# A change to a kernel

A Trainium2 kernel in Tile for eight cores. Each change is traced through the code before it is run; then its result is given, and at the end why.

## The inputs

From the reference program:

~~~python
kernel_name = 'mk_decoder_postln_d1_seqx_r4_542f23'
~~~

The reference program's inputs, by name, type and shape, before any split over the cores:

~~~text
x: bfloat16 [8, 512, 256]
ctx_1024: bfloat16 [8, 512, 256]
L0_attn_Wqkv: bfloat16 [256, 768]
L0_attn_Wout: bfloat16 [256, 256]
L0_xattn_w_q: bfloat16 [256, 256]
L0_xattn_b_q: bfloat16 [256]
L0_xattn_w_k: bfloat16 [256, 256]
L0_xattn_b_k: bfloat16 [256]
L0_xattn_w_v: bfloat16 [256, 256]
L0_xattn_b_v: bfloat16 [256]
L0_xattn_w_o: bfloat16 [256, 256]
L0_xattn_b_o: bfloat16 [256]
L0_ffn_gate_w: bfloat16 [8, 256]
L0_ffn_we_gate: bfloat16 [8, 256, 256]
L0_ffn_we_up: bfloat16 [8, 256, 256]
L0_ffn_we_down: bfloat16 [8, 256, 256]
L0_ffn_ws_gate: bfloat16 [512, 256]
L0_ffn_ws_up: bfloat16 [512, 256]
L0_ffn_ws_down: bfloat16 [256, 512]
~~~

## The kernel

This version passes the check below.

~~~python
import numpy as np
import ml_dtypes
import concourse.bass as bass
from concourse import mybir
BF = mybir.dt.bfloat16
F32 = mybir.dt.float32
U32 = mybir.dt.uint32
ALU = mybir.AluOpType
ACTF = mybir.ActivationFunctionType
AX = mybir.AxisListType
T = 512
D = 256
H = 16
HD = 16
E = 8
LIMIT = 60.0
CAP = 1280
NB = 4
EPS = 1e-5
def input_shard_spec():
    s = ("core_a", "core_b", "hbm")
    return {
        "x": (s, None, None),
        "ctx_1024": (s, None, None),
        "L0_ffn_we_gate": (s, None, None),
        "L0_ffn_we_up": (s, None, None),
        "L0_ffn_we_down": (s, None, None),
    }
def _consts():
    bf = ml_dtypes.bfloat16
    inv_freq = 1.0 / 10000.0 ** (np.arange(0, HD, 2, dtype=np.float32) / HD)
    freqs = np.arange(T, dtype=np.float32)[:, None] * inv_freq[None, :]
    emb = np.concatenate([freqs, freqs], -1)
    cos = np.tile(np.cos(emb).T, (8, 1))
    sin = np.tile(np.sin(emb).T, (8, 1))
    p = np.arange(128)
    hm = (p[:, None] // HD == np.arange(8)[None, :])
    ident = np.eye(128)
    upper = (p[:, None] < p[None, :])
    mask = np.repeat((p[:, None] % 64 // HD == np.arange(4)[None, :])[:, :, None], 128, 2).reshape(128, 512)
    cb = np.concatenate([ident, upper, np.ones((128, 128)), hm, cos, sin, mask], 1).astype(bf)
    iota = np.tile(np.arange(8, dtype=np.float32), (128, 1))
    cf = np.concatenate([np.eye(128), iota, hm], 1).astype(np.float32)
    r = np.arange(8)
    prior = np.tile((r[None, :] < r[:, None]).astype(np.float32)[:, None, :], (1, 128, 1))
    return cb, cf, prior
class K:
    def evac(self, nc):
        return nc.scalar.copy if self.tail else nc.vector.tensor_copy
def load_all(k, tc, ins):
    nc = tc.nc
    cb, cf, prior = _consts()
    k.cb_d = nc.inline_tensor(cb, name="cst_bf")
    k.cf_d = nc.inline_tensor(cf, name="cst_f32")
    k.prior_d = nc.inline_tensor(prior, name="cst_prior")
    p = k.pers
    k.x = p.tile([128, 4, D], BF, name="x")
    k.ctx = p.tile([128, 4, D], BF, name="ctx")
    k.ci = p.tile([128, 392], BF, name="ci")
    k.cs = p.tile([128, 1024], BF, name="cs")
    k.mask = p.tile([128, 4, 128], BF, name="mask")
    k.cf = p.tile([128, 144], F32, name="cf")
    k.prior = p.tile([128, 8], F32, name="prior")
    k.wk_ = p.tile([128, 2, D], BF, name="wk_")
    k.wq_ = p.tile([128, 2, D], BF, name="wq_")
    k.wv_ = p.tile([128, 2, D], BF, name="wv_")
    k.wout = p.tile([128, 2, D], BF, name="wout")
    k.xw = p.tile([128, 4, 2, D], BF, name="xw")
    k.bq = p.tile([128, 2], BF, name="bq")
    k.bvo = p.tile([128, 2, D], BF, name="bvo")
    nc.gpsimd.memset(k.bvo[:], 0.0)
    k.gw = p.tile([8, D], BF, name="gw")
    k.wn = p.tile([128, 3, 2, D], BF, name="wn")
    k.wsn = p.tile([128, 2, 4, D], BF, name="wsn")
    k.wsd = p.tile([128, 2, 2, D], BF, name="wsd")
    k.ident, k.upper, k.ones, k.hmb = k.ci[:, 0:128], k.ci[:, 128:256], k.ci[:, 256:384], k.ci[:, 384:392]
    k.cos, k.sin = k.cs[:, 0:512], k.cs[:, 512:1024]
    k.identf, k.iota8, k.hm = k.cf[:, 0:128], k.cf[:, 128:136], k.cf[:, 136:144]
    r2 = lambda a: a.rearrange("(n p) d -> p n d", p=128)
    W = ins["L0_attn_Wqkv"]
    nc.sync.dma_start(out=k.ci[:], in_=k.cb_d[:, 0:392])
    nc.sync.dma_start(out=k.x[:], in_=r2(ins["x"][0]))
    nc.sync.dma_start(out=k.wq_[:], in_=r2(W[:, 0:256]))
    nc.sync.dma_start(out=k.wk_[:], in_=r2(W[:, 256:512]))
    nc.sync.dma_start(out=k.cs[:], in_=k.cb_d[:, 392:1416])
    nc.sync.dma_start(out=k.mask[:], in_=k.cb_d[:, 1416:1928].rearrange("p (h t) -> p h t", h=4))
    nc.sync.dma_start(out=k.cf[:], in_=k.cf_d[:, :])
    nc.sync.dma_start(out=k.wv_[:], in_=r2(W[:, 512:768]))
    for i, n in enumerate(("gate", "up", "down")):
        nc.sync.dma_start(out=k.wn[:, i], in_=r2(ins["L0_ffn_we_" + n][0]))
    nc.sync.dma_start(out=k.wout[:], in_=r2(ins["L0_attn_Wout"]))
    nc.sync.dma_start(out=k.ctx[:], in_=r2(ins["ctx_1024"][0]))
    for i, n in enumerate(("q", "k", "v", "o")):
        nc.sync.dma_start(out=k.xw[:, i], in_=r2(ins["L0_xattn_w_" + n]))
    with nc.allow_non_contiguous_dma(reason="small bias column load"):
        nc.sync.dma_start(out=k.bq[:], in_=ins["L0_xattn_b_q"].rearrange("(n p) -> p n", p=128))
    nc.sync.dma_start(out=k.bvo[0:1, 0], in_=ins["L0_xattn_b_v"].rearrange("(o d) -> o d", o=1))
    nc.sync.dma_start(out=k.bvo[0:1, 1], in_=ins["L0_xattn_b_o"].rearrange("(o d) -> o d", o=1))
    nc.sync.dma_start(out=k.gw[:], in_=ins["L0_ffn_gate_w"][:, :])
    for i, n in enumerate(("gate", "up")):
        nc.sync.dma_start(out=k.wsn[:, i], in_=r2(ins["L0_ffn_ws_" + n]))
    nc.sync.dma_start(out=k.wsd[:], in_=ins["L0_ffn_ws_down"][:, :].rearrange("(n p) (c i) -> p n c i", p=128, c=2))
    pid = nc.sync.partition_id()
    nc.sync.dma_start(out=k.prior[:], in_=k.prior_d[bass.ds(pid, 1), :, :].rearrange("o p r -> p (o r)"))
def transpose_to(k, nc, dst, srcs, evac):
    ps = k.pm.tile([128, len(srcs), 128], BF, name="tp", tag="m")
    for i, s in enumerate(srcs):
        nc.tensor.transpose(ps[:, i], s, k.ident)
    evac(dst, ps[:])
def keep_warm(k, tc, n, pool, w, r):
    nc = tc.nc
    if pool is k.ps:
        o = pool.tile([128, 1024], F32, name="warm_s", tag="s")
    else:
        o = pool.tile([128, H, HD + 1], F32, name="warm_v", tag="pv")[:].rearrange("p h c -> p (h c)")
    c = r.shape[-1]
    for _ in range(n):
        nc.tensor.matmul(o[:, 0:c], lhsT=w, rhs=r, start=True, stop=True)
def input_T(k, tc, dst, src, evs):
    nc = tc.nc
    for d in range(2):
        transpose_to(k, nc, dst[:, d].rearrange("p (n t) -> p n t", t=128),
                     [src[:, n, d * 128:(d + 1) * 128] for n in range(4)], evs[d])
def rotated(k, tc, w, name, eng):
    r = k.pers.tile([128, 2, D], BF, name=name)
    sv = w[:].rearrange("p n (i two) -> p n i two", two=2)
    dv = r[:].rearrange("p n (i two) -> p n i two", two=2)
    eng.tensor_scalar(dv[:, :, :, 0], sv[:, :, :, 1], -1.0, 1.0, ALU.mult, ALU.mult)
    eng.tensor_copy(dv[:, :, :, 1], sv[:, :, :, 0])
    return r
def self_k(k, tc, t, tok):
    nc = tc.nc
    c = slice(t * 128, (t + 1) * 128)
    n = tok.stop - tok.start
    ps = k.pm.tile([128, n], F32, name="qp", tag="m")
    pr = k.pm.tile([128, n], F32, name="qr", tag="m")
    for d in range(2):
        nc.tensor.matmul(ps[:], lhsT=k.wk_[:, d, c], rhs=k.xT[:, d, tok], start=(d == 0), stop=(d == 1))
    for d in range(2):
        nc.tensor.matmul(pr[:], lhsT=k.wkr[:, d, c], rhs=k.xT[:, d, tok], start=(d == 0), stop=(d == 1))
    a = k.wk.tile([128, n], BF, name=f"ra{n}")
    b = k.wk.tile([128, n], BF, name=f"rb{n}")
    nc.vector.tensor_tensor(a[:], ps[:], k.cos[:, tok], ALU.mult)
    nc.vector.tensor_tensor(b[:], pr[:], k.sin[:, tok], ALU.mult)
    nc.vector.tensor_tensor(k.sK[:, t, tok], a[:], b[:], ALU.add)
def mask_q(k, tc, q, qm, ts=(0, 1)):
    for t in ts:
        tc.nc.vector.tensor_tensor(qm[:, t], q[:, t].unsqueeze(1).to_broadcast([128, 4, 128]), k.mask[:], ALU.mult)
def self_q_part(k, tc, b, q, qm, ts):
    nc = tc.nc
    tok = slice(b * 128, (b + 1) * 128)
    n = len(ts)
    ps = k.pm.tile([128, 2, n, 128], F32, name="sq", tag="m")
    for i, w in enumerate((k.wq_, k.wqr)):
        for j, t in enumerate(ts):
            for d in range(2):
                nc.tensor.matmul(ps[:, i, j], lhsT=w[:, d, t * 128:(t + 1) * 128], rhs=k.xT[:, d, tok], start=(d == 0), stop=(d == 1))
    a = k.wk.tile([128, n, 128], BF, name=f"qa{n}")
    c = k.wk.tile([128, n, 128], BF, name=f"qb{n}")
    nc.vector.tensor_tensor(a[:], ps[:, 0], k.cos[:, tok].unsqueeze(1).to_broadcast([128, n, 128]), ALU.mult)
    nc.vector.tensor_tensor(c[:], ps[:, 1], k.sin[:, tok].unsqueeze(1).to_broadcast([128, n, 128]), ALU.mult)
    nc.vector.tensor_tensor(q[:, ts[0]:ts[-1] + 1], a[:], c[:], ALU.add)
    mask_q(k, tc, q, qm, ts)
def self_q(k, tc, b):
    q = k.qp.tile([128, 2, 128], BF, name="q")
    qm = k.qp.tile([128, 2, 4, 128], BF, name="qm")
    self_q_part(k, tc, b, q, qm, (0, 1))
    return q, qm
def vproj_half(k, tc, va, half, srcT, w, bias, ev):
    nc = tc.nc
    ps = k.pm.tile([128, 2, D], F32, name="vps", tag="m")
    for j in range(2):
        n = half * 2 + j
        for d in range(2):
            nc.tensor.matmul(ps[:, j], lhsT=srcT[:, d, n * 128:(n + 1) * 128], rhs=w(d), start=(d == 0), stop=(d == 1 and bias is None))
        if bias is not None:
            nc.tensor.matmul(ps[:, j], lhsT=k.ones, rhs=bias, start=False, stop=True)
    ev(va[:, half * 2:half * 2 + 2, :, 0:HD], ps[:].rearrange("p j (h c) -> p j h c", c=HD))
def cross_w(k, tc, i, ev):
    transpose_to(k, tc.nc, k.xwT[:, i].rearrange("p a (b c) -> p (a b) c", c=128),
                 [k.xw[:, i, b, a * 128:(a + 1) * 128] for a in range(2) for b in range(2)], ev)
def cross_k(k, tc, t, ev):
    nc = tc.nc
    ps = k.pm.tile([128, T], F32, name="xk", tag="m")
    for d in range(2):
        nc.tensor.matmul(ps[:], lhsT=k.xwT[:, 1, d, t * 128:(t + 1) * 128], rhs=k.cT[:, d], start=(d == 0), stop=(d == 1))
    ev(k.xK[:, t], ps[:])
def cross_q(k, tc, x1T):
    nc = tc.nc
    ps = k.pm.tile([128, 2, 128], F32, name="xq", tag="m")
    for t in range(2):
        for d in range(2):
            nc.tensor.matmul(ps[:, t], lhsT=k.xwT[:, 0, d, t * 128:(t + 1) * 128], rhs=x1T[:, d], start=(d == 0), stop=(d == 1))
    q = k.qp.tile([128, 2, 128], BF, name="xq_")
    nc.vector.tensor_tensor(q[:], ps[:], k.bqf[:].unsqueeze(2).to_broadcast([128, 2, 128]), ALU.add)
    qm = k.qp.tile([128, 2, 4, 128], BF, name="xqm", bufs=3)
    mask_q(k, tc, q, qm)
    return q, qm
def gate_w(k, tc):
    nc = tc.nc
    ps = k.pm.tile([128, 2, 8], BF, name="gps", tag="m")
    for d in range(2):
        nc.tensor.transpose(ps[:, d], k.gw[:, d * 128:(d + 1) * 128], k.ident[0:8, 0:8])
    nc.vector.tensor_copy(k.gwT[:], ps[:])
def shared_w(k, tc, e, m):
    nc = tc.nc
    blk = (lambda a, b: k.wsn[:, m, e * 2 + b, a * 128:(a + 1) * 128]) if m < 2 else (
        lambda a, b: k.wsd[:, b, e, a * 128:(a + 1) * 128])
    ev = nc.vector.tensor_copy if m < 2 else (lambda o, i: nc.vector.tensor_scalar(o, i, 0.5, None, ALU.mult))
    transpose_to(k, nc, k.wsT[:, e, m].rearrange("p a (b c) -> p (a b) c", c=128),
                 [blk(a, b) for a in range(2) for b in range(2)], ev)
def weight(k, e, m, a):
    if e >= 8:
        return k.wsT[:, e - 8, m, a]
    o = (m * 2 + a) * D
    return k.wT[:, e, o:o + D]
def norms(k, tc, src, n, dst):
    nc = tc.nc
    sq = k.wk.tile([128, 2, n * 128], BF, name=f"nsq{n}")
    nc.gpsimd.tensor_tensor(sq[:], src, src, ALU.mult)
    yield 0.0, 6
    ps = k.pm.tile([128, 16, n], F32, name="nps", tag="m")
    for t in range(2):
        for j in range(n):
            nc.tensor.matmul(ps[:, t * 8:(t + 1) * 8, j], lhsT=sq[:, t, j * 128:(j + 1) * 128], rhs=k.hmb, start=True, stop=True)
    nc.vector.tensor_reduce(dst, ps[:], AX.X, ALU.max)
    yield 0.05 * n, 0
def bound(k, tc):
    nc = tc.nc
    nq = k.sm.tile([128, 2, 2, 16], F32, name="nq")
    nc.vector.tensor_reduce(nq[:, 0], k.nq[:].rearrange("p f b h -> p f h b"), AX.X, ALU.max)
    nc.vector.tensor_copy(nq[:, 1], k.nk[:])
    yield 0.0, 1
    ps = k.pm.tile([32, 2, 128], F32, name="bps", tag="m")
    for i in range(2):
        nc.tensor.transpose(ps[:, i], nq[:, i].rearrange("p f h -> p (f h)"), k.identf)
    mx = k.sm.tile([32, 2], F32, name="bmx")
    nc.vector.tensor_reduce(mx[:], ps[:], AX.X, ALU.max)
    pr = k.sm.tile([32, 1], F32, name="bpr")
    nc.vector.tensor_tensor(pr[:], mx[:, 0:1], mx[:, 1:2], ALU.mult)
    nc.vector.tensor_scalar(k.safe[:], pr[:], (4.0 * LIMIT) ** 2, None, ALU.is_le)
    yield 0.3, 0
class Phase:
    def __init__(self, k, tc, Km, VA, q):
        self.k, self.tc, self.Km, self.VA, self.q = k, tc, Km, VA, q
        self.s, self.pt, self.pv = {}, {}, {}
    def qk(self, b, u):
        k, nc = self.k, self.tc.nc
        t, kt = u // 4, u % 4
        s = k.ps.tile([128, 2, 4, 128], F32, name="s", tag="s")
        for g in range(2):
            r = slice(64 * g, 64 * g + 64)
            nc.tensor.matmul(s[:, g].rearrange("p h q -> p (h q)"), lhsT=self.Km[r, t, kt * 128:(kt + 1) * 128],
                             rhs=self.q[b][r, t].rearrange("p h q -> p (h q)"), start=True, stop=True, tile_position=(64 * g, 0))
        self.s[b, u] = s
    def exp(self, b, u):
        k, nc = self.k, self.tc.nc
        pt = k.pp.tile([128, 2, 4, 128], BF, name="pt")
        nc.scalar.activation(pt[:], self.s.pop((b, u))[:], ACTF.Exp, scale=0.25)
        self.pt[b, u] = pt
    def idle(self, b, n):
        k, nc = self.k, self.tc.nc
        for _ in range(n):
            nc.tensor.matmul(self.pv[b][:, 0:8].rearrange("p h c -> p (h c)"), lhsT=k.wz[:, 0:128], rhs=k.wz[:, 0:8 * (HD + 1)], start=False, stop=False)
    def av(self, b, u):
        k, nc = self.k, self.tc.nc
        if u == 0:
            self.pv[b] = k.pv.tile([128, H, HD + 1], F32, name="pv", tag="pv")
        pt, t, kt = self.pt.pop((b, u)), u // 4, u % 4
        for hh in range(8):
            h = t * 8 + hh
            nc.tensor.matmul(self.pv[b][:, h], lhsT=pt[:, hh // 4, hh % 4], rhs=self.VA[:, kt, h], start=(u + hh == 0), stop=(u == 7 and hh == 7))
def normalise(k, tc, pv):
    nc = tc.nc
    rc = k.sm.tile([128, H], F32, name="rc")
    nc.vector.reciprocal(rc[:], pv[:, :, HD])
    att = k.wk.tile([128, D], BF, name="att")
    nc.vector.tensor_tensor(att[:].rearrange("p (h c) -> p h c", c=HD), pv[:, :, 0:HD],
                            rc[:].unsqueeze(2).to_broadcast([128, H, HD]), ALU.mult)
    return att
def safe_attention(k, tc, qm, Km, VA):
    nc = tc.nc
    pv = k.pv.tile([128, H, HD + 1], F32, name="pv", tag="pv")
    for h in range(H):
        s = k.pm.tile([128, T], F32, name="fs", tag="m")
        g = h // 4 % 2
        r = slice(64 * g, 64 * g + 64)
        nc.tensor.matmul(s[:], lhsT=qm[r, h // 8, h % 4], rhs=Km[r, h // 8], start=True, stop=True, tile_position=(64 * g, 0))
        mx = k.sm.tile([128, 1], F32, name="fmx")
        nc.vector.tensor_reduce(mx[:], s[:], AX.X, ALU.max)
        nc.vector.tensor_scalar(mx[:], mx[:], -0.25, None, ALU.mult)
        pr = k.wk.tile([128, 4, 128], BF, name="fp")
        nc.scalar.activation(pr[:].rearrange("p n t -> p (n t)"), s[:], ACTF.Exp, bias=mx[:], scale=0.25)
        pt = k.wk.tile([128, 4, 128], BF, name="fpt")
        transpose_to(k, nc, pt[:], [pr[:, n] for n in range(4)], nc.vector.tensor_copy)
        for kt in range(4):
            nc.tensor.matmul(pv[:, h], lhsT=pt[:, kt], rhs=VA[:, kt, h], start=(kt == 0), stop=(kt == 3))
    return normalise(k, tc, pv)
def layernorm(k, tc, h, out, rs=None):
    nc = tc.nc
    st = k.sm.tile([128, 6], F32, name="st")
    mv = k.sm.tile([128, 2], F32, name="mv")
    nc.vector.bn_stats(st[:], h)
    nc.vector.bn_aggr(mv[:], st[:])
    ve = k.sm.tile([128, 1], F32, name="ve")
    nc.vector.tensor_scalar(ve[:], mv[:, 1:2], EPS, None, ALU.add)
    if rs is None:
        rs = k.sm.tile([128, 1], F32, name="rs")[:]
    nc.gpsimd.tensor_tensor(rs, ve[:], k.mhalf[:], ALU.pow)
    yield 0.0, 3
    nc.vector.tensor_scalar(out, h, mv[:, 0:1], rs, ALU.subtract, ALU.mult)
def post_attn(k, tc, att, w, resid, bias, x1):
    nc = tc.nc
    aT = k.wk.tile([128, 2, 128], BF, name="aT")
    ps = k.pm.tile([128, 2, 128], BF, name="atp", tag="m")
    for d in range(2):
        nc.tensor.transpose(ps[:, d], att[:, d * 128:(d + 1) * 128], k.ident)
    k.evac(nc)(aT[:], ps[:])
    yield 0.15, 1
    po = k.pm.tile([128, D], F32, name="po", tag="m")
    h = k.wk.tile([128, D], F32, name="hres", bufs=3)
    if bias is not None:
        nc.tensor.matmul(po[:], lhsT=k.ones, rhs=bias, start=True, stop=False)
    for d in range(2):
        nc.tensor.matmul(po[:], lhsT=aT[:, d], rhs=w(d), start=(d == 0 and bias is None), stop=(d == 1))
    nc.vector.tensor_tensor(h[:], po[:], resid, ALU.add)
    yield 0.3, 0
    yield from layernorm(k, tc, h[:], x1)
def transpose_f32(k, tc, x1, dsts):
    nc = tc.nc
    ps = k.pm.tile([128, 2, 128], F32, name="xtp", tag="m")
    for d in range(2):
        nc.tensor.transpose(ps[:, d], x1[:, d * 128:(d + 1) * 128], k.identf)
    k.evac(nc)(dsts[0], ps[:])
    for o in dsts[1:]:
        nc.gpsimd.tensor_copy(o, dsts[0])
def route(k, tc, b, x2Tf):
    nc = tc.nc
    lp = k.pm.tile([128, 8], F32, name="lp", tag="m")
    for d in range(2):
        nc.tensor.matmul(lp[:], lhsT=x2Tf[:, d], rhs=k.gwT[:, d], start=(d == 0), stop=(d == 1))
    mx = k.sm.tile([128, 8], F32, name="mx")
    ix = k.sm.tile([128, 8], U32, name="ix")
    nc.vector.max(mx[:], lp[:])
    nc.vector.max_index(ix[:], mx[:], lp[:])
    nc.vector.tensor_tensor(k.sel[:, b], k.iota8.unsqueeze(1).to_broadcast([128, 2, 8]), ix[:, 0:2].unsqueeze(2).to_broadcast([128, 2, 8]), ALU.is_equal)
    return mx
def route_w(k, tc, b, mx):
    nc = tc.nc
    ex = k.sm.tile([128, 8], F32, name="ex")
    nc.vector.tensor_scalar(ex[:], mx[:], mx[:, 0:1], None, ALU.subtract)
    nc.scalar.activation(ex[:], ex[:], ACTF.Tanh, scale=0.5)
    yield 0.1, 1
    z = k.sm.tile([128, 1], F32, name="z")
    om = k.sm.tile([128, 8], F32, name="om")
    nc.vector.tensor_scalar(om[:], ex[:], -1.0, 1.0, ALU.mult, ALU.add)
    nc.vector.reciprocal(om[:], om[:])
    nc.vector.scalar_tensor_tensor(ex[:], ex[:], 1.0, om[:], ALU.add, ALU.mult, accum_out=z[:])
    den = k.sm.tile([128, 1], F32, name="den")
    nc.vector.scalar_tensor_tensor(den[:], z[:], 1e-20, ex[:, 1:2], ALU.mult, ALU.add)
    nc.vector.tensor_tensor(den[:], den[:], ex[:, 0:1], ALU.add)
    nc.vector.reciprocal(den[:], den[:])
    w = k.sm.tile([128, 2], F32, name="w")
    nc.vector.tensor_scalar(w[:], ex[:, 0:2], den[:], 0.5, ALU.mult, ALU.mult)
    w1 = k.sm.tile([128, 8], F32, name="w1")
    nc.vector.tensor_scalar(w1[:], k.sel[:, b, 1], w[:, 1:2], None, ALU.mult)
    nc.vector.scalar_tensor_tensor(k.wts[:, b], k.sel[:, b, 0], w[:, 0:1], w1[:], ALU.mult, ALU.add)
def count_send(k, tc, cc, every, sem):
    nc = tc.nc
    cp = k.pm.tile([128, 9], F32, name="cp", tag="m")
    for m in range(4):
        for j in range(2):
            nc.tensor.matmul(cp[:, 0:8], lhsT=k.ones, rhs=k.sel[:, m, j], start=(m + j == 0), stop=(m + j == 4))
    nc.tensor.matmul(cp[:, 8:9], lhsT=k.ones[0:32, :], rhs=k.safe[:], start=True, stop=True)
    cnt = k.sm.tile([128, 9], F32, name="cnt")
    nc.vector.tensor_copy(cnt[:], cp[:])
    inc = cc.remote_dma_broadcast_einops(every[:], cnt[:], remote_sem=sem, repeat="R p f -> S p R f")
    cc.wait_inc(sem, inc, acquire=[every[:]])
def local_pos(k, tc):
    nc = tc.nc
    cl = k.pm.tile([128, 4, 8], F32, name="cl", tag="m")
    for n in range(4):
        for m in range(n + 1):
            for j in range(2):
                nc.tensor.matmul(cl[:, n], lhsT=k.upper if m == n else k.ones, rhs=k.sel[:, m, j], start=(m + j == 0), stop=(m == n and j == 1))
    loc = k.sm.tile([128, 4, 8], F32, name="loc")
    nc.vector.tensor_copy(loc[:], cl[:])
    return loc
def capacity(k, tc, every, loc, comb):
    nc = tc.nc
    m = k.sm.tile([128, 8, 8], F32, name="cm")
    nc.vector.tensor_tensor(m[:], every[:, :, 0:8], k.prior[:].unsqueeze(2).to_broadcast([128, 8, 8]), ALU.mult)
    off = k.sm.tile([128, 8], F32, name="off")
    nc.vector.tensor_reduce(off[:], m[:].rearrange("p r e -> p e r"), AX.X, ALU.add)
    pos = k.sm.tile([128, 4, 8], F32, name="pos")
    nc.vector.tensor_tensor(pos[:], loc[:], off[:].unsqueeze(1).to_broadcast([128, 4, 8]), ALU.add)
    nc.vector.scalar_tensor_tensor(comb[:], pos[:], float(CAP), k.wts[:], ALU.is_lt, ALU.mult)
PAIRS = ((8, 9), (0, 1), (2, 3), (4, 5), (6, 7))
def moe_pair(k, tc, b, n, x2T, x2, y0, eo):
    yield from moe_stages(k, tc, b, n, x2T, x2, y0, eo)
    k.pairs[b] += 1
def moe_stages(k, tc, b, n, x2T, x2, y0, eo):
    nc = tc.nc
    pr = PAIRS[n]
    act = k.ap.tile([128, 2, 2, 128], BF, name="act")
    s = k.wk.tile([128, 2, 2, 128], F32, name="sil", bufs=3)
    s2 = k.wk.tile([128, 2, 2, 128], BF, name="sil2")
    f = lambda a: a.rearrange("p j i t -> p (j i t)")
    u = None
    def up(m, ps):
        for j, e in enumerate(pr):
            for it in range(2):
                for d in range(2):
                    nc.tensor.matmul(ps[:, j, it], lhsT=weight(k, e, m, d)[:, it * 128:(it + 1) * 128], rhs=x2T[:, d], start=(d == 0), stop=(d == 1))
    if k.tail:
        gu = k.ps.tile([128, 2, 2, 2, 128], F32, name="gu", tag="s")
        g, u = gu[:, 0], gu[:, 1]
    else:
        g = k.pm.tile([128, 2, 2, 128], F32, name="g", tag="m")[:]
    up(0, g)
    yield 0.5, 1
    if u is None:
        u = k.pm.tile([128, 2, 2, 128], F32, name="u", tag="m")[:]
    up(1, u)
    if k.exps_done:
        nc.scalar.activation(f(s2[:]), f(g), ACTF.Silu)
        nc.vector.scalar_tensor_tensor(f(act[:]), f(s2[:]), 2.0, f(u), ALU.mult, ALU.mult)
    else:
        nc.scalar.activation(f(s[:]), f(g), ACTF.Tanh, scale=0.5)
        nc.vector.scalar_tensor_tensor(f(s2[:]), f(s[:]), 1.0, f(g), ALU.add, ALU.mult)
        if k.tail:
            us = k.wk.tile([128, 2, 2, 128], BF, name="us")
            nc.scalar.copy(f(us[:]), f(u))
            u = us[:]
        nc.vector.tensor_tensor(f(act[:]), f(u), f(s2[:]), ALU.mult)
    yield 0.5, 2
    if n == 0:
        y = k.pm.tile([128, D], F32, name="y", tag="m")
        for j in range(2):
            for it in range(2):
                nc.tensor.matmul(y[:], lhsT=act[:, j, it], rhs=weight(k, 8 + j, 2, it), start=(j == 0 and it == 0), stop=(j == 1 and it == 1))
        nc.vector.tensor_tensor(y0, y[:], x2, ALU.add)
        yield 0.5, 0
    else:
        y = k.pm.tile([128, 2, D], F32, name="ye", tag="m")
        for j in range(2):
            for it in range(2):
                nc.tensor.matmul(y[:, j], lhsT=act[:, j, it], rhs=weight(k, pr[j], 2, it), start=(it == 0), stop=(it == 1))
        if k.comb is not None:
            yield 0.5, 1
            for j in range(2):
                c = k.comb[:, b, pr[j]:pr[j] + 1]
                if j in VIA_ACT:
                    k.weighted[b].append(pr[j])
                    nc.scalar.activation(eo[:, pr[j]], y[:, j], ACTF.Copy, scale=c)
                else:
                    nc.vector.scalar_tensor_tensor(y0, y[:, j], c, y0, ALU.mult, ALU.add)
            yield 0.0, 0
        else:
            k.waiting[b] += list(pr)
            yield 0.5, 1
            nc.scalar.copy(eo[:, pr[0]:pr[0] + 2], y[:])
            yield 0.0, 0
def combine(k, tc, b, comb, eo, y0, out, rs=None):
    nc = tc.nc
    h = y0
    if es := k.waiting[b] + k.weighted[b]:
        dg = k.wk.tile([128, 8, 128], BF, name="dg")
        for i, e in enumerate(k.waiting[b]):
            if i % 8 < 5:
                nc.vector.tensor_scalar(dg[:, e], k.ident, comb[:, b, e:e + 1], None, ALU.mult)
            else:
                nc.scalar.activation(dg[:, e], k.ident, ACTF.Copy, scale=comb[:, b, e:e + 1])
        yield 0.0, 0
        y = k.pm.tile([128, D], F32, name="yc", tag="m")
        for e in es:
            nc.tensor.matmul(y[:], lhsT=k.ident if e in k.weighted[b] else dg[:, e], rhs=eo[:, e], start=(e == es[0]), stop=(e == es[-1]))
        ht = k.wk.tile([128, D], F32, name="hres", bufs=3)
        nc.vector.tensor_tensor(ht[:], y[:], y0, ALU.add)
        h = ht[:]
    yield from layernorm(k, tc, h, out, rs)
def output(k, tc, cc, out, b, mine, dst, sems):
    nc = tc.nc
    n = 128 // len(sems)
    parts = [slice(i * n, (i + 1) * n) for i in range(len(sems))]
    incs = [cc.remote_dma_broadcast_einops(dst[p], mine[p], remote_sem=sem, repeat="R p f -> S p R f") for p, sem in zip(parts, sems)]
    for p, sem, inc in zip(parts, sems, incs):
        cc.wait_inc(sem, inc, acquire=[dst[p]])
        nc.sync.dma_start(out=out[:, b * 128 + p.start:b * 128 + p.stop].rearrange("r p d -> p r d"), in_=dst[p])
BA, BX = 0.5, 0.5
def run(gen):
    for _ in gen:
        pass
SW = 4
IDLE = 0.3
VIA_ACT = (0, 1)
class Fillers:
    def __init__(self, k, tc):
        self.k, self.tc = k, tc
        self.step, self.urgent, self.queue, self.credit = 0, [], [], 0.0
    def add(self, gen, urgent=False, delay=0):
        (self.urgent if urgent else self.queue).append([self.step + delay, gen])
    def tick(self, budget, live=2):
        self.credit = have = min(self.credit + budget, 1.2)
        for item in list(self.urgent):
            while item[0] <= self.step:
                r = next(item[1], None)
                if r is None:
                    self.urgent.remove(item)
                    break
                self.credit -= r[0]
                item[0] = self.step + r[1]
        progress = True
        while self.credit > 0 and progress and self.queue:
            progress = False
            for item in self.queue[:live]:
                if item[0] <= self.step:
                    r = next(item[1], None)
                    progress = True
                    if r is None:
                        self.queue.remove(item)
                    else:
                        self.credit -= r[0]
                        item[0] = self.step + r[1]
                    break
        self.step += 1
        return have - self.credit
    def sweep(self, live):
        for item in self.queue[:live]:
            if item[0] <= self.step:
                r = next(item[1], None)
                if r is None:
                    self.queue.remove(item)
                else:
                    item[0] = self.step + r[1]
        self.step += 1
    @property
    def busy(self):
        return bool(self.urgent or self.queue)
def simple(pe, *fs):
    def gen():
        for f in fs:
            f()
            yield pe, 0
    return gen()
def kernel(tc, ins, outs):
    nc = tc.nc
    out = outs[0]
    k = K()
    k.exps_done = k.tail = False
    k.pairs = [0] * NB
    k.comb = None
    k.waiting = [[] for _ in range(NB)]
    k.weighted = [[] for _ in range(NB)]
    ET = mybir.EngineType
    from contextlib import ExitStack
    with ExitStack() as es:
        k.pers = es.enter_context(tc.sbuf_pool(name="pers", bufs=1))
        k.wk = es.enter_context(tc.sbuf_pool(name="wk", bufs=2))
        k.qp = es.enter_context(tc.sbuf_pool(name="qp", bufs=2))
        k.ap = es.enter_context(tc.sbuf_pool(name="ap", bufs=3))
        k.sm = es.enter_context(tc.sbuf_pool(name="sm", bufs=2))
        k.pp = es.enter_context(tc.sbuf_pool(name="pp", bufs=5))
        k.ps = es.enter_context(tc.psum_pool(name="ps", bufs=2))
        k.pm = es.enter_context(tc.psum_pool(name="pm", bufs=3))
        k.pv = es.enter_context(tc.psum_pool(name="pvp", bufs=1))
        p = k.pers
        cast = nc.vector.tensor_copy
        k.mhalf = p.tile([128, 1], F32, name="mhalf")
        k.sel = p.tile([128, 4, 2, 8], BF, name="sel")
        k.wts = p.tile([128, 4, 8], F32, name="wts")
        k.nq = p.tile([128, 2, 4, 16], F32, name="nq")
        k.nk = p.tile([128, 2, 16], F32, name="nk")
        k.safe = p.tile([32, 1], BF, name="safe")
        k.xT = p.tile([128, 2, T], BF, name="xT")
        k.cT = p.tile([128, 2, T], BF, name="cT")
        k.sK = p.tile([128, 2, T], BF, name="sK")
        k.xK = p.tile([128, 2, T], BF, name="xK")
        k.sV = p.tile([128, 4, H, HD + 1], BF, name="sV")
        k.xV = p.tile([128, 4, H, HD + 1], BF, name="xV")
        k.xwT = p.tile([128, 4, 2, D], BF, name="xwT")
        k.bqf = p.tile([128, 2], F32, name="bqf")
        k.gwT = p.tile([128, 2, 8], F32, name="gwT")
        k.wsT = p.tile([128, 2, 3, 2, D], BF, name="wsT")
        k.wTm = p.tile([128, 3, 2, D], BF, name="wTm")
        k.wT = p.tile([128, 8, 3 * 2 * D], BF, name="wT")
        x1 = p.tile([128, 4, D], F32, name="x1")
        x2 = p.tile([128, 4, D], F32, name="x2")
        y0 = x2
        x2T = p.tile([128, 4, 2, 128], BF, name="x2T")
        eo = p.tile([128, 4, 8, D], BF, name="eo")
        every = p.tile([128, 8, 9], F32, name="everycnt")
        comb = p.tile([128, 4, 8], F32, name="comb")
        mine = p.tile([128, 4, D], BF, name="mine")
        dst = [p.tile([128, 8, D], BF, name=f"every{b}") for b in range(NB)]
        unsafe = p.tile([128, 1], mybir.dt.int32, name="unsafe")
        def expert_w():
            for m in range(3):
                transpose_to(k, nc, k.wTm[:, m].rearrange("p a (b c) -> p (a b) c", c=128),
                             [k.wn[:, m, b, a * 128:(a + 1) * 128] for a in range(2) for b in range(2)], cast)
                if m < 2:
                    yield 0.3, 0
            with tc.collective(replica_groups=[list(range(8))], shared_outs=[k.wT[:]], sems=1) as cc:
                (recv,) = cc.sems
                inc = cc.remote_dma_broadcast_einops(k.wT[:], k.wTm[:].rearrange("p m a d -> p (m a d)"), remote_sem=recv, repeat="R p f -> S p R f")
                cc.wait_inc(recv, inc, acquire=[k.wT[:]])
            yield 0.3, 0
        F = Fillers(k, tc)
        load_all(k, tc, ins)
        nc.gpsimd.memset(k.mhalf[:], -0.5)
        warm = p.tile([128, 1], F32, name="warm")
        nc.scalar.activation(warm[:], k.mhalf[:], ACTF.Exp)
        nc.gpsimd.memset(k.sV[:, :, :, HD:HD + 1], 1.0)
        nc.gpsimd.memset(k.xV[:, :, :, HD:HD + 1], 1.0)
        es2 = es.enter_context(ExitStack())
        sq, xq = {}, {}
        sqm, xqm = {}, {}
        A = Phase(k, tc, k.sK, k.sV, sqm)
        with tc.manual_schedule(engines={ET.PE, ET.DVE, ET.Activation}):
            k.wz = p.tile([128, 512], BF, name="wz")
            nc.vector.memset(k.wz[:], 0.0)
            keep_warm(k, tc, 6, k.ps, k.wz[:, 0:128], k.wz[:])
            k.wqr = rotated(k, tc, k.wq_, "wqr", nc.vector)
            k.wkr = rotated(k, tc, k.wk_, "wkr", nc.gpsimd)
            input_T(k, tc, k.xT, k.x, (nc.scalar.copy, cast))
            sq[0] = k.qp.tile([128, 2, 128], BF, name="q")
            sqm[0] = k.qp.tile([128, 2, 4, 128], BF, name="qm")
            self_q_part(k, tc, 0, sq[0], sqm[0], (0,))
            self_k(k, tc, 0, slice(0, 256))
            keep_warm(k, tc, 5, k.ps, k.wz[:, 0:128], k.wz[:])
            A.qk(0, 0)
            A.qk(0, 1)
            self_k(k, tc, 0, slice(256, 512))
        for h in range(2):
            vproj_half(k, tc, k.sV, h, k.xT, lambda d: k.wv_[:, d], None, cast)
        self_q_part(k, tc, 0, sq[0], sqm[0], (1,))
        self_k(k, tc, 1, slice(0, 512))
        X = Phase(k, tc, k.xK, k.xV, xqm)
        xwv = lambda d: k.xwT[:, 2, d]
        def q_next(b):
            sq[b], sqm[b] = self_q(k, tc, b)
            yield 0.6, 0
            yield from norms(k, tc, sq[b][:], 1, k.nq[:, 0, b])
        def end_self(b, att):
            yield from post_attn(k, tc, att, lambda d: k.wout[:, d], k.x[:, b], None, x1[:, b])
            yield 0, 1
            x1T = k.wk.tile([128, 2, 128], BF, name="x1T")
            transpose_f32(k, tc, x1[:, b], [x1T[:]])
            yield 0.3, 1
            xq[b], xqm[b] = cross_q(k, tc, x1T)
            yield 0.3, 0
            yield from norms(k, tc, xq[b][:], 1, k.nq[:, 1, b])
        def end_cross(b, att):
            yield from post_attn(k, tc, att, lambda d: k.xwT[:, 3, d], x1[:, b], k.bvo[:, 1], x2[:, b])
            yield 0, 1
            x2Tf = k.wk.tile([128, 2, 128], F32, name="x2Tf")
            transpose_f32(k, tc, x2[:, b], [x2Tf[:], x2T[:, b]])
            for n in range(5):
                F.add(moe_pair(k, tc, b, n, x2T[:, b], x2[:, b], y0[:, b], eo[:, b]), delay=1)
            yield 0.3, 1
            mo = route(k, tc, b, x2Tf)
            if b < NB - 1:
                yield 0.1, 0
                yield from route_w(k, tc, b, mo)
            else:
                k.last_w = route_w(k, tc, b, mo)
        F.add(norms(k, tc, sq[0][:], 1, k.nq[:, 0, 0]), delay=3)
        F.add(expert_w(), delay=2)
        F.add(norms(k, tc, k.sK[:], 4, k.nk[:, 0]), delay=4)
        F.add(simple(0.3, lambda: input_T(k, tc, k.cT, k.ctx, (cast, cast))))
        F.add(simple(0.3, lambda: cross_w(k, tc, 0, cast), lambda: cast(k.bqf[:], k.bq[:]), lambda: cross_w(k, tc, 1, cast)))
        F.add(simple(0.5, lambda: cross_k(k, tc, 0, cast), lambda: cross_k(k, tc, 1, cast)))
        F.add(simple(0.3, lambda: cross_w(k, tc, 2, cast), lambda: cross_w(k, tc, 3, cast)))
        F.add(norms(k, tc, k.xK[:], 4, k.nk[:, 1]))
        F.add(simple(0.6, *[lambda h=h: vproj_half(k, tc, k.xV, h, k.cT, xwv, k.bvo[:, 0], cast) for h in range(2)]))
        F.add(simple(0.1, lambda: gate_w(k, tc)))
        F.add(simple(0.3, *[lambda e=e, m=m: shared_w(k, tc, e, m) for e in range(2) for m in range(3)]))
        units = [(ph, b, u) for ph, b in ((A, 0), (A, 1), (A, 2), (X, 0), (A, 3), (X, 1), (X, 2), (X, 3)) for u in range(8)]
        for i, (ph, b, u) in enumerate(units):
            ph.exp(b, u)
            if i + 2 < len(units):
                units[i + 2][0].qk(*units[i + 2][1:])
            if u % 2:
                ph.av(b, u - 1)
                ph.av(b, u)
            if ph is A and u == 1 and b + 1 < NB:
                F.add(q_next(b + 1), urgent=True)
            if u == 7:
                att = normalise(k, tc, ph.pv.pop(b))
                F.add((end_self if ph is A else end_cross)(b, att), urgent=True, delay=1)
            used = F.tick(BA if ph is A else BX)
            if 0 < u < 7:
                ph.idle(b, int(max(0.0, IDLE - used) / 0.07))
            if i == 50:
                F.add(bound(k, tc))
            if i == 44:
                oc = es2.enter_context(tc.collective(replica_groups=[list(range(8))], shared_outs=[every[:]] + [d[:] for d in dst], sems=6))
        k.tail = k.exps_done = True
        chains = [item[1] for item in F.urgent]
        F.urgent.clear()
        while chains:
            with tc.high_priority():
                chains = [c for c in chains if next(c, None) is not None]
            F.tick(0.6, live=3)
        with tc.high_priority():
            count_send(k, tc, oc, every, oc.sems[0])
            loc = local_pos(k, tc)
            run(k.last_w)
        for _ in range(4):
            F.tick(0.6, live=3)
        with tc.high_priority():
            capacity(k, tc, every, loc, comb)
        k.comb = comb
        def finish(b):
            rs = mine[:, b - 1, 0:2].bitcast(F32) if b == NB - 1 else None
            yield from combine(k, tc, b, comb, eo[:, b], y0[:, b], mine[:, b], rs)
            output(k, tc, oc, out, b, mine[:, b], dst[b], oc.sems[1 + b:2 + b] if b < NB - 1 else oc.sems[NB:])
        b, last = 0, None
        while b < NB or last:
            if b < NB and k.pairs[b] == 5 and last is None:
                last = finish(b)
                b += 1
            if last:
                with tc.high_priority():
                    if next(last, None) is None:
                        last = None
            F.sweep(SW)
        es2.close()
        fl = k.sm.tile([128, 1], F32, name="fl")
        nc.vector.tensor_reduce(fl[:], every[:, :, 8], AX.X, ALU.add)
        nc.vector.tensor_scalar(unsafe[:], fl[:], 8 * 32 - 0.5, None, ALU.is_lt)
        flag = nc.values_load(unsafe[0:1, 0:1], min_val=0, max_val=1)
        with tc.If(flag > 0):
            k.tail = k.exps_done = False
            k.waiting = [[] for _ in range(NB)]
            k.weighted = [[] for _ in range(NB)]
            for b in range(NB):
                q, qm = self_q(k, tc, b)
                att = safe_attention(k, tc, qm, k.sK, k.sV)
                run(post_attn(k, tc, att, lambda d: k.wout[:, d], k.x[:, b], None, x1[:, b]))
            for b in range(NB):
                x1T = k.wk.tile([128, 2, 128], BF, name="x1T")
                transpose_f32(k, tc, x1[:, b], [x1T[:]])
                q, qm = cross_q(k, tc, x1T)
                att = safe_attention(k, tc, qm, k.xK, k.xV)
                run(post_attn(k, tc, att, lambda d: k.xwT[:, 3, d], x1[:, b], k.bvo[:, 1], x2[:, b]))
                x2Tf = k.wk.tile([128, 2, 128], F32, name="x2Tf")
                transpose_f32(k, tc, x2[:, b], [x2Tf[:], x2T[:, b]])
                run(route_w(k, tc, b, route(k, tc, b, x2Tf)))
            with tc.collective(replica_groups=[list(range(8))], shared_outs=[every[:]] + [d[:] for d in dst], sems=5) as oc:
                count_send(k, tc, oc, every, oc.sems[0])
                loc = local_pos(k, tc)
                capacity(k, tc, every, loc, comb)
                for b in range(NB):
                    for n in range(5):
                        run(moe_pair(k, tc, b, n, x2T[:, b], x2[:, b], y0[:, b], eo[:, b]))
                    run(combine(k, tc, b, comb, eo[:, b], y0[:, b], mine[:, b]))
                    output(k, tc, oc, out, b, mine[:, b], dst[b], oc.sems[1 + b:2 + b])
~~~

## The check

Each version is built for the chip and then run in the instruction-level simulator with its race detector on. The run must end, and the outputs must be finite and agree with the reference within bounds. A version can fail by a data race, a semaphore race, a deadlock, NaN or inf, wrong values, a read of memory that it has not written, or a refusal by the build. The simulator fills memory that was never written with NaN and refuses most reads of bytes that still belong to an earlier tile. Tile gives a tile its slot at its first write; tiles of one tag take their slots in the order in which the code first writes them, while other ready work may be reordered; a deadlock over slots is found when the kernel is built.

## Change 1, to the kernel above

~~~diff
--- before.py
+++ after.py
@@ -1,3 +1,4 @@
+from itertools import zip_longest
 import numpy as np
 import ml_dtypes
 import concourse.bass as bass
@@ -491,6 +492,9 @@
 def run(gen):
     for _ in gen:
         pass
+def both(a, b):
+    for _ in zip_longest(a, b):
+        yield
 SW = 4
 IDLE = 0.3
 VIA_ACT = (0, 1)
@@ -650,6 +654,7 @@
             xq[b], xqm[b] = cross_q(k, tc, x1T)
             yield 0.3, 0
             yield from norms(k, tc, xq[b][:], 1, k.nq[:, 1, b])
+        late_w = []
         def end_cross(b, att):
             yield from post_attn(k, tc, att, lambda d: k.xwT[:, 3, d], x1[:, b], k.bvo[:, 1], x2[:, b])
             yield 0, 1
@@ -659,11 +664,11 @@
                 F.add(moe_pair(k, tc, b, n, x2T[:, b], x2[:, b], y0[:, b], eo[:, b]), delay=1)
             yield 0.3, 1
             mo = route(k, tc, b, x2Tf)
-            if b < NB - 1:
+            if b < NB - 2:
                 yield 0.1, 0
                 yield from route_w(k, tc, b, mo)
             else:
-                k.last_w = route_w(k, tc, b, mo)
+                late_w.append(route_w(k, tc, b, mo))
         F.add(norms(k, tc, sq[0][:], 1, k.nq[:, 0, 0]), delay=3)
         F.add(expert_w(), delay=2)
         F.add(norms(k, tc, k.sK[:], 4, k.nk[:, 0]), delay=4)
@@ -705,7 +710,7 @@
         with tc.high_priority():
             count_send(k, tc, oc, every, oc.sems[0])
             loc = local_pos(k, tc)
-            run(k.last_w)
+            run(both(*late_w))
         for _ in range(4):
             F.tick(0.6, live=3)
         with tc.high_priority():
~~~

### Trace

1. The hunks in order:
 - A `zip_longest` import.
 - A host-side generator `both(a, b)` that steps two generators by turns.
 - `late_w = []` inside `kernel`, ahead of `end_cross`.
 - The condition moves from `b < NB - 1` to `b < NB - 2`, so blocks 2 and 3 store `route_w` instead of running it. This touches the `sm` tags `mx`, `ex`, `z`, `om`, `den`, `w`, `w1`, and `k.wts[:, 2]`.
 - `run(k.last_w)` becomes `run(both(*late_w))`. No semaphore, bank or shape is edited.

2. Does `late_w` hold exactly two entries at the call? `both` takes two arguments. With `NB = 4`, b=0 and b=1 take the inline branch, while b=2 and b=3 append. (X,2) ends at i=55, and its `end_cross` is added with delay 1. The steps run as follows: 56 transposes `att`, 57 projects and starts layernorm (delay 3), 60 ends layernorm, 61 does `transpose_f32`, 62 calls `route` and appends. (X,3) ends at i=63, and its generator goes into `chains`, which loops until every one is exhausted. Both entries exist, in the order 2, 3.

3. Does `zip_longest` finish both generators? `route_w` has one yield. Round 1 traces the subtraction and Tanh for block 2, then for block 3. In round 2 block 2 resumes, traces everything up to its `k.wts` write and ends; a fill value replaces it and block 3 is still stepped, which traces its remainder and ends. Only then does zip stop. Plain `zip` would have abandoned block 3 in round 2; this one does not. The outer `run` ignores the yielded values.

4. Does `mx` survive the longer hold? `sm` has `bufs=2`. The tag's order is mx0, mx1, mx2, mx3. mx3 needs mx1's slot, whose last reader is the subtraction in `route_w(1)`. (X,1) ends at i=47, so that code is traced at about step 54, well before `route(3)`. mx2 keeps the other slot until round 1. No fifth `mx` is written before both are consumed; the next is in the `tc.If` block. `ix` dies within `route`, so it is not held.

5. Could the interleave form a slot cycle on `ex`? ex2 and ex3 are first written in round 1, live together in two slots. ex1 and ex0 have all readers traced earlier, so their release waits on nothing new. In round 2 `z`, `om`, `den`, `w` and `w1` are requested for block 2 and then for block 3, one of each per block, and block 2's are fully used before block 3's are written. Even with reordering, two slots cover two instances. No instruction of block 2 reads anything made by block 3.

6. Who writes `k.wts[:, 2]` before its first read? The only reader is `capacity`, via `k.wts[:]` in the `scalar_tensor_tensor`. It is traced after `run(both(...))` and four ticks, so Tile orders it behind all four block writes. `route_w` also reads `k.sel[:, 2]`, written by `route(2)` at step 62 and not overwritten before the If. `moe_stages` and `combine` read `comb`, never `wts`.

7. What of `count_send` and `local_pos`? They read `k.sel` for all four blocks and `k.safe`, none of it produced by `route_w`. Their `cnt` and `loc` tags are separate from those above.

8. Does the filler schedule shift into trouble? Block 2 no longer charges 0.1 at its two yields near steps 62 and 63, so credit rises slightly and a queue stage may trace earlier. `bound`, queued after i=50, can only come sooner, so `k.safe` is no more at risk. An extra `idle` at u=6 adds zero products from `wz` into a `pv` already opened by the `start=True` at u=0, so values hold.

9. Can an earlier or later MoE stage break `pm` with three slots? `g` is read by its activation and multiply; `u` is allocated separately if `k.tail` changed between stages because `u is None`. A held `y` is released by copies or weighted reads that need only `y`. The choice between `waiting` and `weighted` is recorded per pair, so `combine` accepts either split.

10. Engines and operands are those of the old `route_w`: DVE on SBUF fp32 and a Tanh on ScalarE. On the emergency path `route_w` is called directly and `k.last_w` has no remaining reader.

11. Forecast: no fault found. The riskiest access is the delayed read of mx2 after mx3 was allocated, closed by `sm` having `bufs=2`; the read of `k.wts` is closed by `capacity` following `run(both(*late_w))`. A small residue remains for the shifted filler order.

Verdict before the run: it passes the check (chance of passing: 93 in 100).

### Result

The version passed the check.

## Why change 1 passed

A near version read memory that it had not written, or went out of bounds:

~~~text
concourse.bass_interp.WorkerFailure: Worker process crashed during simulation: 1 (exit code 1), 2 (exit code 1), 3 (exit code 1), 4 (exit code 1), 7 (exit code 1), 8 (exit code 1)
Worker 1 raised RuntimeError: Attempt to read data for sbuf tensor wts_123 (id: 8) accessed memory that's partially uninitialized
(The other workers' errors are in this exception's `raised`, and on stderr.)
~~~

From that version to this one:

~~~diff
--- before.py
+++ after.py
@@ -1,2 +1,3 @@
+from itertools import zip_longest
 import numpy as np
 import ml_dtypes
@@ -493,5 +494,5 @@
         pass
 def both(a, b):
-    for _ in zip(a, b):
+    for _ in zip_longest(a, b):
         yield
 SW = 4
~~~

The place most easily broken is the end of `both`. Each `route_w` generator has a single `yield`, and its last statement, after that yield, is the only write of `k.wts[:, b]`.

On the second round block 2's generator resumes, writes `k.wts[:, 2]` and raises StopIteration. `zip_longest` fills its place and still steps block 3's generator, which writes `k.wts[:, 3]`.

The near version had `for _ in zip(a, b):`. By Python's rule, `zip` stops at the first exhausted argument, so block 3's generator stays at its yield. Nothing on that path writes `k.wts[:, 3]`, and `capacity` reads all of `k.wts[:]`. The message agrees: `wts_123` is "partially uninitialized". It does not name the block; block 3 follows from the code.

The rest holds too. `late_w` receives blocks 2 and 3 in order before the call. Tag `mx` has two slots (`sm`, `bufs=2`), and `mx[1]` is consumed at tick 54, before `route` of block 3 writes its own. The two `ex` tiles held together fit in two slots, and no generator reads the other's tiles.

On a chip. No chip run of this version is shown, and a pass in the simulator leaves that open.

The trace in hindsight. Step 3 decided it: it named plain `zip` as the form that abandons block 3, which the near run then showed. Step 6 supplied the reader.

Step 8 is false in "its two yields near steps 62 and 63": `yield 0.1, 0` leaves the item due, so both 0.1 charges fell in tick 62, and tick 63 only resumed the tail.

Step 8's "can only come sooner, so `k.safe` is no more at risk" does not follow, since running sooner is itself the risk for a reader. What closes it is that the credit differs only from tick 62, while the last `k.nq` write, in block 3's `end_self`, comes at tick 52.

Step 9 is false in "weighted reads that need only `y`": they also read `comb` through `scale=c`, so they wait for `capacity`. No slot cycle follows, because `capacity` takes no `pm` tile and the `pm` tiles that feed it, `cp` and `cl` among them, are traced before those weighted `y` tiles are first written.

Step 10's "DVE on SBUF fp32" is too broad: `route_w` also reads `k.sel`, which is a `BF` tile. The change leaves those operands as they were.

The result settles the residue about filler order for this schedule in the simulator.

To carry over. When generators with work after their last yield are interleaved, step each to exhaustion by hand and check that the write after the last yield of the later one is reached before its reader.
